# A change to a kernel

A Trainium2 kernel in raw Bass. Each change is traced through the code before it is run; then its result is given, and at the end why.

## The inputs

From the reference program:

~~~python
kernel_name = 'mk_vit_tower_cls_d1_tok_img1024_r4_9cdd1b'
~~~

The reference program's inputs, by name, type and shape:

~~~text
x: float32 [64, 3, 96, 96]
cls_tok: float32 [1, 1, 256]
L0_tok_pixel_masks: float32 [4, 1, 168, 168]
L0_tok_conv_w: float32 [256, 3, 14, 14]
L0_tok_class_emb: float32 [256]
L0_tok_la_ln_q_g: float32 [256]
L0_tok_la_ln_q_b: float32 [256]
L0_tok_la_wq: float32 [256, 256]
L0_tok_la_ln_kv_g: float32 [256]
L0_tok_la_ln_kv_b: float32 [256]
L0_tok_la_wkv: float32 [256, 512]
L0_tok_la_proj_w: float32 [256, 256]
L0_tok_la_proj_b: float32 [256]
L0_tok_ga_ln_q_g: float32 [256]
L0_tok_ga_ln_q_b: float32 [256]
L0_tok_ga_wq: float32 [256, 256]
L0_tok_ga_ln_kv_g: float32 [256]
L0_tok_ga_ln_kv_b: float32 [256]
L0_tok_ga_wkv: float32 [256, 512]
L0_tok_ga_proj_w: float32 [256, 256]
L0_tok_ga_proj_b: float32 [256]
L0_tok_mod_w: float32 [256, 256]
L0_tok_mod_b: float32 [256]
L0_attn_Wq: float32 [256, 128]
L0_attn_Wk: float32 [256, 32]
L0_attn_Wv: float32 [256, 64]
L0_attn_Wp: float32 [256, 256]
L0_attn_bp: float32 [256]
L0_ffn_gate_w: float32 [256, 8]
L0_ffn_gate_up_w: float32 [8, 256, 1024]
L0_ffn_down_w: float32 [8, 512, 256]
~~~

## The kernel

This version passes the check below. Parts that the changes do not touch are left out, as marked.

~~~python
from contextlib import ExitStack
import numpy as np
import concourse.bass as bass
import concourse.mybir as mybir
from concourse.alu_op_type import AluOpType as ALU
F32 = mybir.dt.float32
F32R = mybir.dt.float32r
ACT = mybir.ActivationFunctionType
AX = mybir.AxisListType
P = 128
B = 64
PATCH, GRID = 14, 6
KC = 3 * PATCH * PATCH
KCH = [(k * P, min(P, KC - k * P)) for k in range(-(-KC // P))]
C = 256
CC = C // P
NW = 9
TILES = 2 * NW
GT = 3
GROUPS = TILES // GT
HL, DL = 8, 32
T = 6
# ... lines 23 to 27 left out
RT = 3
ROWS = RT * P
EPS = 1e-5
HI, LO = 0, 1
PRODUCTS = [(HI, HI), (HI, LO), (LO, HI)]
# ... lines 33 to 41 left out
VSTEPS = 5
# ... lines 43 to 58 left out
NTOK = (T - 1) * B + 1
# ... lines 60 to 64 left out
ROW_TOKEN, ROW_WEIGHT, ROW = C, C + 1, C + 2
RING = 3
ROW_RING = 6
# ... lines 68 to 74 stand in the diff
        out[name] = (at, width)
        at += width
# ... lines 77 to 83 left out
CON_W, CON_N = columns([("ident", P), ("alibi", PAIRS * HS), ("headmask", CC * HL), ("expand", C),
                        ("earlier", E * E), ("later", E * E)])
BIAS_W, BIAS_N = columns([("proj_b", C), ("mod_b", C), ("bp", C)])
# ... lines 87 to 103 stand in the diff
LOAD_OF = (0, 1, 2, 2, 3)
CONV_BANK = [*range(EARLY * GT)] + [(i + 1) % 2 for i in range(EARLY * GT, TILES)]
WARM = 8
FILLS = [
# ... lines 108 to 119 stand in the diff
SPLIT_N = max(2 * 2 * len(KCH) * GT * P + 2 * len(KCH) * C + 2 * 2 * CC * GT * P + 2 * CC * 2 * C,
              2 * FQ * 2 * FFN_A + 2 * CC * ROWS + 2 * 2 * 2 * C + 2 * ROWS + RT * GATHERED * P + 2 * RT * C)
def tower_kernel(nc, xa, xb, conv_w, tok_w, att_w, consts, biases, rows, ffn_w, out):
    ctx = ExitStack()
    with ctx:
        def sb(name, shape, dt=F32):
            return ctx.enter_context(nc.sbuf_tensor(name, shape, dt))
        def sem(name):
            return ctx.enter_context(nc.semaphore(name))
# ... lines 129 to 145 left out
        rstd = sb("rstd", [P, len(LNS), GT])
# ... lines 147 to 149 left out
        kv_rows = sb("kv_rows", [P, 3, NW, C])
        keys = kv_rows[:, 0, :, :]
        sc = sb("sc", [P, 2, NW, HL])
# ... lines 153 to 159 left out
        lor = sb("lor", [P, 2, C])
        loT = sb("loT", [P, 2, CC, P])
        gwvc = sb("gwvc", [P, CC, C])
# ... lines 163 to 230 left out
        red, redb, rednorm, q_rows, redsum = carve(window[:, :], *[(2, C)] * 5)
        vprod = sb("vprod", [P, NW, C])
# ... lines 233 to 237 left out
        xs, cws, lns, wkvs = carve(split[:, :], (2, 2, len(KCH) * GT * P), (2, len(KCH), C),
# ... lines 239 to 242 left out
        (hT,) = carve(tok[:, 0:CC * 3 * C], (T, CC, 2, B))
# ... lines 244 to 266 left out
        bank = [ctx.enter_context(nc.psum_tensor(f"bank{i}", [P, 512], F32)) for i in range(8)]
# ... lines 268 to 285 left out
        filled = [sem(f"filled{i}") for i in range(8)]
        drained = [sem(f"drained{i}") for i in range(8)]
# ... lines 288 to 297 left out
        x_in = [sem(f"x_in{g}") for g in range(GROUPS)]
# ... lines 299 to 303 left out
        stats_done, moments_done, veps_done, nmr_done = sem("stats_done"), sem("moments_done"), sem("veps_done"), sem("nmr_done")
        rstd_done, normed_done, act_normed = sem("rstd_done"), sem("normed_done"), sem("act_normed")
        redb_done = sem("redb_done")
        sum_step = sem("sum_step")
        vprod_step = sem("vprod_step")
        pool_values, dve_values = sem("pool_values"), sem("dve_values")
        soft_step = sem("soft_step")
        key_step = sem("key_step")
        exp_done = sem("exp_done")
# ... lines 313 to 318 stand in the diff
        gwv_scaled, vsum_step = sem("gwv_scaled"), sem("vsum_step")
        att_step, aexp_done = [sem(f"att_step{k}") for k in range(3)], [sem(f"aexp_done{k}") for k in range(3)]
# ... lines 321 to 335 left out
        def wait_route(eng, name):
            eng.wait_ge(route_step, ROUTE.index(name) + 1)
        def wait_free(eng, b, name):
            n = FILLS[b].index(name)
            if n:
                eng.wait_ge(drained[b], n)
        def wait_full(eng, b, name):
            eng.wait_ge(filled[b], FILLS[b].index(name) + 1)
        def wait_copied(eng, b, name):
            eng.wait_ge(drained[b], FILLS[b].index(name) + 1)
# ... lines 346 to 472 left out
        def _(pe):
            def conv(i):
# ... lines 475 to 488 left out
            def early_products(g, k, ms):
                n = KCH[k][1]
                for m in ms:
                    px, pw = PRODUCTS[m]
# ... lines 493 to 513 left out
            def turn(b, name, pieces):
# ... lines 515 to 532 left out
            def weight_mean():
# ... lines 534 to 538 left out
                mm.then_inc(filled[7], 1)
            def two_chunk(b, name, lhs, rhs):
# ... lines 541 to 543 left out
                mm.then_inc(filled[b], 1)
            def window_query_turn(wt):
                wait_normed(pe, f"red{wt}")
                turn(RED_BANK[wt], f"redT{wt}", [rednorm[:, wt, c * P:(c + 1) * P] for c in range(CC)])
# ... lines 548 to 550 left out
            def keys_values(i):
                g, j = divmod(i, GT)
                for c in range(CC):
                    wait_copied(pe, 2 + c, f"turn{g}")
                b = 4 + i % KV_BANKS
                wait_free(pe, b, f"kv{i}")
                for c in range(CC):
                    for m, (px, pw) in enumerate(PRODUCTS):
                        a, aw = (c * GT + j) * P, 2 * c * C
# ... lines 560 to 565 stand in the diff
                for c in range(CC):
                    mm = pe.transpose(bank[1][:, 2 * c:2 * c + 2], crow[0:2, c * P:(c + 1) * P], ident[0:2, 0:2])
                mm.then_inc(filled[1], 1)
            def class_query():
# ... lines 570 to 575 left out
                mm.then_inc(filled[1], 1)
            def class_keys():
# ... lines 578 to 583 left out
                mm.then_inc(filled[1], 1)
            def class_keys_mean():
                wait_free(pe, 1, "u_mean")
                for c in range(CC):
                    mm = pe.matmul(bank[1][:, 0:HL], mean_w[:, :], u[:, c, :], start=(c == 0), stop=(c == CC - 1))
                mm.then_inc(filled[1], 1)
            def class_values_mean():
                wait_free(pe, 7, "gwv_mean")
# ... lines 592 to 597 left out
                for c in range(CC):
                    mm = pe.matmul(bank[7][:, 0:C], mean_w[:, :], gwvc[:, c, :], start=(c == 0), stop=(c == CC - 1))
                mm.then_inc(filled[7], 1)
            def first_aggregate():
                pe.wait_ge(vsum_step, 2)
                for c in range(CC):
                    turn(c, "agg0", [vprod[:, 0, c * P:(c + 1) * P]])
            def summed_turn(out, piece, first, last):
                return pe.matmul(out, piece, ident, start=first, stop=last, is_transpose=True)
# ... lines 607 to 619 stand in the diff
                    wait_copied(pe, 3, "turn5")
                else:
                    wait_copied(pe, 5, f"kv{TILES - 1}")
                pe.matmul(bank[LO_BANK[wt]][:, 0:C], ident, redb[:, wt, :], start=True, stop=False)
            def local_rows(wt):
                for c in range(CC):
                    wait_copied(pe, c, f"agg{wt}")
                for c in range(CC):
                    mm = pe.matmul(bank[LO_BANK[wt]][:, 0:C], aggT[:, c, :], proj[:, c, :], start=False, stop=(c == CC - 1))
                mm.then_inc(lo_full, 1)
            def local_columns(wt):
                pe.wait_ge(lo_copied, wt + 1)
                turn(LOT_BANK[wt], f"loT{wt}", [lor[:, wt, c * P:(c + 1) * P] for c in range(CC)])
            def patch_begin(wt):
                wait_free(pe, ROW_BANK[wt], f"wp{wt}")
                pe.wait_ge(bias_in, 64)
                pe.matmul(bank[ROW_BANK[wt]][:, 0:C], ident, brow("mod_b"), start=True, stop=False)
            def patch_rows(wt):
                wait_copied(pe, LOT_BANK[wt], f"loT{wt}")
                for c in range(CC):
                    mm = pe.matmul(bank[ROW_BANK[wt]][:, 0:C], loT[:, wt, c, :], mod[:, c, :], start=False, stop=(c == CC - 1))
                mm.then_inc(h_full, 1)
            def global_scores(wt):
                wait_copied(pe, LOT_BANK[wt], f"loT{wt}")
                if wt == 0:
                    wait_copied(pe, 1, "u_mean")
                    pe.wait_ge(lo_copied, 1)
                for c in range(CC):
# ... lines 648 to 660 stand in the diff
                wait_free(pe, 1, "gagg")
                for m in range(CC):
                    for wt in range(2):
                        mm = pe.matmul(bank[1][:, m * B:(m + 1) * B], gprod[:, wt, m * P:(m + 1) * P], both_halves[:, :],
                                       start=(wt == 0), stop=(wt == 1))
                mm.then_inc(filled[1], 1)
            def class_begin():
                pe.wait_ge(lo_copied, 2)
                pe.wait_ge(base_done, 1)
                pe.matmul(bank[ROW_BANK[2]][:, 0:C], ident, base[:, :], start=True, stop=False)
            def class_rows():
                wait_copied(pe, 1, "gagg")
                for c in range(CC):
                    mm = pe.matmul(bank[ROW_BANK[2]][:, 0:C], gaggT[:, c, :], gproj[:, c, :], start=False, stop=(c == CC - 1))
# ... lines 675 to 681 stand in the diff
                    conv(i)
            def keys_values_group(g):
                for i in range(GT * g, GT * (g + 1)):
                    keys_values(i)
# ... lines 686 to 705 left out
            keys_values_group(2)
# ... lines 707 to 709 left out
            keys_values_group(3)
# ... lines 711 to 713 left out
            window_query(1)
            class_query()
# ... lines 716 to 722 stand in the diff
            def qkv(name, part=None):
                b, tokens = QKV[name]
                wait_free(pe, b, name)
                w = QW + KW + VW
                for n, t in enumerate(tokens):
                    if part in (None, n):
                        for c in range(CC):
                            mm = pe.matmul(bank[b][:, n * w:(n + 1) * w], hT[:, t, c, :, :].rearrange("p s b -> p (s b)"),
                                           wqkv[:, c, :], start=(c == 0), stop=(c == CC - 1))
                if part in (None, len(tokens) - 1):
                    mm.then_inc(filled[b], 1)
            def tile_qkv(j, name, part=None):
                wait_copied(pe, 2, f"in{j}")
                qkv(name, part)
            def turn_context(k, b):
# ... lines 738 to 742 left out
                mm.then_inc(filled[b], 1)
            def out_proj(j, copied):
# ... lines 745 to 751 left out
                mm.then_inc(filled[b], 1)
            def turn_mid(j, b):
                wait_normed(pe, f"mid{j}")
                turn(b, f"mid{j}", [midn[:, j, c * P:(c + 1) * P] for c in range(CC)])
            def router(j, b):
                wait_copied(pe, b, f"mid{j}")
                n = COL_TILES.index(j)
                for c in range(CC):
                    for m, (px, pw) in enumerate(PRODUCTS):
                        mm = pe.matmul(bank[2][:, j * GATE_COLS:(j + 1) * GATE_COLS], ms[:, px, c, n * P:(n + 1) * P],
                                       spread(gsplit[:, pw, c, :], 1, GATE_COPIES),
                                       start=(c == 0 and m == 0), stop=(c == CC - 1 and m == 2))
                return mm
# ... lines 765 to 800 stand in the diff
            wait_copied(pe, 0, "qkv0")
# ... lines 802 to 804 left out
            out_proj(0, [(3, "ctx0")])
# ... lines 806 to 811 left out
            out_proj(2, [(3, "ctx0"), (1, "ctx2")])
# ... lines 813 to 819 left out
            pe.wait_ge(drained[2], len(FILLS[2]))
# ... lines 821 to 971 left out
        def _(act):
# ... lines 973 to 995 left out
            def turned(g):
                if g >= 2:
                    i = GT * (g - 1) - 1
                    wait_full(act, 4 + i % KV_BANKS, f"kv{i}")
                for c in range(CC):
                    wait_full(act, 2 + c, f"turn{g}")
                    act.copy(lns[:, g % 2, HI, c * GT * P:(c + 1) * GT * P], bank[2 + c][:, 0:GT * P]).then_inc(turned_hi, 1)
            def two_pieces(b, name, dst, gain, shift):
                wait_full(act, b, name)
                affine(dst[:, 0, :], bank[b][:, 0:P], gain, shift, 0)
                affine(dst[:, 1, :], bank[b][:, P:2 * P], gain, shift, 1).then_inc(drained[b], 1)
            def query_copy(wt):
                b = QUERY_BANK[wt]
                wait_full(act, b, f"q{wt}")
                act.copy(q_rows[:, wt, :], bank[b][:, 0:C]).then_inc(drained[b], 1)
            def keys_values_copy(g, j=None):
                for i in range(GT * g, GT * (g + 1)) if j is None else (GT * g + j,):
                    wt, n = divmod(i, NW)
                    b = 4 + i % KV_BANKS
                    wait_full(act, b, f"kv{i}")
                    if i >= NW:
                        act.wait_ge(soft_step, 2 * ((i - NW) // GT + 1))
                    k = LNS.index(f"conv{g}")
# ... lines 1019 to 1024 stand in the diff
            def aggregate_copy(wt, c):
                wait_full(act, c, f"agg{wt}")
                wait_copied(act, 6, "bv")
                act.activation(aggT[:, c, :], bank[c][:, 0:P], ACT.Identity, bias=bv[:, c:c + 1]).then_inc(drained[c], 1)
            def normalise(dst, src, name):
                act.wait_ge(nmr_done, SHIFTED.index(name) + 1)
                k = LNS.index(name)
                return act.activation(dst, src, ACT.Identity, scale=rstd[:, k, 0:1], bias=nmr[:, k:k + 1])
            def in_normalise(j):
                normalise(inn[:, j, :], bank[ROW_BANK[j]][:, 0:C], f"in{j}").then_inc(act_normed, 1)
            def residual_copy(j):
# ... lines 1036 to 1038 left out
                act.copy(acc[:, j, :], bank[b][:, 0:C]).then_inc(drained[b], 1)
            def local_copy(wt):
                act.wait_ge(lo_full, wt + 1)
                act.copy(lor[:, wt, :], bank[LO_BANK[wt]][:, 0:C]).then_inc(lo_copied, 1)
            def h_copy(j):
                act.wait_ge(stats_done, LNS.index(f"in{j}") + 1)
                rows = slice(0 if j < 2 else B, P)
                act.copy(acc[rows, j, :], bank[ROW_BANK[j]][rows, 0:C]).then_inc(h_copied, 1)
            def class_values_scaled():
                act.wait_ge(tok_rest_in, 16)
                for c in range(CC):
                    ins = act.activation(gwvc[:, c, :], gwv[:, c, :], ACT.Identity, scale=w_tok("gkv_g")[:, c:c + 1])
                ins.then_inc(gwv_scaled, 1)
            def copy_pair(b, name, dst):
                wait_full(act, b, name)
                act.copy(dst[:, :, :].rearrange("p c n -> p (c n)"), bank[b][:, 0:2 * P]).then_inc(drained[b], 1)
# ... lines 1055 to 1092 left out
            keys_values_copy(2)
# ... lines 1094 to 1096 left out
            keys_values_copy(3)
            turned(5)
            two_pieces(0, "redT1", redT, "q_g", "q_b")
            keys_values_copy(4, 0)
            query_copy(1)
            keys_values_copy(4, 1)
            keys_values_copy(4, 2)
            wait_full(act, CONV_BANK[TILES - 1], f"conv{TILES - 1}")
# ... lines 1105 to 1111 stand in the diff
                for c in range(CC):
                    ins = act.copy(hT[:, t0:t1 + 1, c, :, :],
                                   spread(bank[2][:, c * P:(c + 1) * P].rearrange("p (t b) -> p t b", t=2), 2, 2))
                ins.then_inc(drained[2], 1)
            def qkv_copy(name):
                b, tokens = QKV[name]
                ts = slice(tokens[0], tokens[-1] + 1)
                wait_full(act, b, name)
                w = QW + KW + VW
                got = bank[b][:, 0:len(tokens) * w].rearrange("p (t n) -> p t n", n=w)
                act.copy(q6[0:B, ts, :], got[0:B, :, 0:QW // 2])
                act.copy(q6[B:P, ts, :], got[B:P, :, QW // 2:QW])
                act.copy(k6[:, ts, :, :], spread(got[:, :, QW:QW + KW], 2, 2))
                act.copy(v6[:, ts, :, :], spread(got[:, :, QW + KW:w], 2, 2)).then_inc(drained[b], 1)
            def attention_exp(k):
                act.wait_ge(att_step[k], 3)
                pairs = slice(PAIR_AT[k], PAIR_AT[k + 1])
                act.activation(p6[:, pairs, :], s6c[:, pairs, :], ACT.Exp, scale=DQ ** -0.5).then_inc(aexp_done[k], 1)
            def context_copy(k, b):
# ... lines 1131 to 1133 left out
                act.copy(ctxT[:, :, slots[0]:slots[-1] + 1, :].rearrange("p s t b -> p t s b"),
                         bank[b][:, 0:len(slots) * P].rearrange("p (t s b) -> p t s b", s=2, b=B)).then_inc(drained[b], 1)
            def experts_input_hi(j, b):
                n = COL_TILES.index(j)
                wait_full(act, b, f"mid{j}")
                act.copy(ms[:, HI, :, n * P:(n + 1) * P], bank[b][:, 0:2 * P].rearrange("p (c n) -> p c n", c=CC)).then_inc(m_hi, 1)
            def tile_weights_hi(s, piece):
# ... lines 1141 to 1143 left out
                    act.wait_ge(*((tile_a_used, FQ * (s - 2) + piece + 1) if s > 1 else (up_ready, piece + 1)))
                act.copy(tile_aws[s % 2][:, piece, HI, :].rearrange("p (q n) -> p q n", q=FQ),
# ... lines 1146 to 1164 stand in the diff
            for wt in range(2):
                k = LNS.index(f"pool{wt}")
# ... lines 1167 to 1181 stand in the diff
            attention_exp(1)
            tile_weights_hi(0, 2)
# ... lines 1184 to 1218 left out
            def out_hi(s):
# ... lines 1220 to 1223 left out
                act.activation(eo[:, s % 2, HI, :], bank[6][:, 0:C], ACT.Identity,
                               scale=xr[:, s % ROW_RING, ROW_WEIGHT:ROW_WEIGHT + 1]).then_inc(tile_out_hi, 1)
# ... lines 1226 to 1258 left out
        def _(pool):
# ... lines 1260 to 1281 left out
            def reciprocal_root(name, n, parts=P):
                k = LNS.index(name)
                pool.wait_ge(veps_done, k + 1)
                pool.tensor_tensor(rstd[0:parts, k, 0:n], veps[0:parts, k, 0:n], mhalf[0:parts, 0:n], ALU.pow).then_inc(rstd_done, 1)
            def negative_mean(name):
                k = LNS.index(name)
                pool.wait_ge(rstd_done, k + 1)
                pool.tensor_scalar(nmr[:, k:k + 1], mv[:, k, 0, 0:1], rstd[:, k, 0:1], -1.0, ALU.mult, ALU.mult).then_inc(nmr_done, 1)
# ... lines 1290 to 1344 left out
            def picked():
                wait_route(pool, "place")
                for j in range(RT):
                    ins = pool.tensor_scalar(onehot[:, j, 0, :], token_row[:, 1:P + 1], place[:, j, 0:1], None, ALU.is_equal)
                ins.then_inc(onehot_done, 1)
# ... lines 1350 to 1355 left out
            def way_back(s):
                wait_rows(pool, s)
                if s >= 2:
                    pool.wait_ge(given, s - 1)
# ... lines 1360 to 1366 stand in the diff
                pool.wait_ge(vsum_step, n - 1) if n > 1 else None
                pool.tensor_tensor(vprod[:, 0, :], vprod[:, 0, :], vprod[:, n, :], ALU.add).then_inc(vsum_step, 1)
# ... lines 1369 to 1391 stand in the diff
            pool.wait_ge(att_step[2], ATT)
            token_values(pool, 5, 0, SHARE).then_inc(pool_values, 1)
            pool.wait_ge(att_step[1], ATT)
            token_values(pool, 3, 0, SHARE).then_inc(pool_values, 1)
            reciprocal_root("mid0", 1)
            pool.tensor_copy(xrow[:, :, :, ROW_TOKEN], spread(token_of[:, :], 2, PICKS)).then_inc(rows_ready, 1)
            reciprocal_root("mid2", 1)
            reciprocal_root("mid1", 1)
# ... lines 1400 to 1418 left out
        def _(dve):
            def moments(name, rows, parts=P):
                k = LNS.index(name)
                for j, r in enumerate(rows):
                    ins = dve.bn_stats(stats[0:parts, j, :], r)
                ins.then_inc(stats_done, 1)
                dve.wait_ge(stats_done, k + 1)
                for j in range(len(rows)):
                    ins = dve.bn_aggr(mv[0:parts, k, j, :], stats[0:parts, j, :])
                ins.then_inc(moments_done, 1)
                dve.wait_ge(moments_done, k + 1)
                dve.tensor_scalar(veps[0:parts, k, 0:len(rows)], mv[0:parts, k, 0:len(rows), 1], EPS, None,
                                  ALU.add).then_inc(veps_done, 1)
            def normalise(name, rows, outs, parts=P):
                k = LNS.index(name)
                dve.wait_ge(rstd_done, k + 1)
                for j, (r, o) in enumerate(zip(rows, outs)):
                    ins = dve.tensor_scalar(o, r, mv[0:parts, k, j, 0:1], rstd[0:parts, k, j:j + 1], ALU.subtract, ALU.mult)
                if name in NORMED:
                    ins.then_inc(normed_done, 1)
                return ins
            def group_rows(g):
                wt, n = divmod(g * GT, NW)
                return [pe_rows[:, wt, n + j, :] for j in range(GT)]
            def group_moments(g):
                for i in range(GT * g, GT * (g + 1)):
                    wait_copied(dve, CONV_BANK[i], f"conv{i}")
                moments(f"conv{g}", group_rows(g))
            def window_mean(wt):
                dve.wait_ge(sum_step, NW * (wt + 1))
                moments(f"red{wt}", [red[:, wt, :]])
# ... lines 1450 to 1468 stand in the diff
                dve.tensor_reduce(sc[:, wt, ns, :], keys[:, ns, :].rearrange("p n (h d) -> p n h d", h=HL), AX.X,
                                  ALU.add).then_inc(soft_step, 1)
            def score_maximum(wt):
                dve.wait_ge(soft_step, SOFT * wt + 6)
                dve.tensor_reduce(smx[:, wt, :], sc[:, wt, :, :].rearrange("p n h -> p h n"), AX.X, ALU.max).then_inc(soft_step, 1)
                dve.wait_ge(soft_step, SOFT * wt + 7)
                dve.tensor_tensor(scs[:, wt, :, :], sc[:, wt, :, :], spread(smx[:, wt, :], 1, NW), ALU.subtract).then_inc(soft_step, 1)
            def window_weights(wt):
                dve.wait_ge(exp_done, wt + 1)
                dve.tensor_reduce(ssum[:, wt, :], pr[:, wt, :, :].rearrange("p n h -> p h n"), AX.X, ALU.add).then_inc(soft_step, 1)
                dve.wait_ge(soft_step, SOFT * wt + 9)
                dve.reciprocal(srec[:, wt, :], ssum[:, wt, :]).then_inc(soft_step, 1)
                dve.wait_ge(soft_step, SOFT * wt + 10)
                dve.tensor_tensor(pn[:, wt, :, :], pr[:, wt, :, :], spread(srec[:, wt, :], 1, NW), ALU.mult).then_inc(soft_step, 1)
            def value_products(wt, k):
                dve.wait_ge(soft_step, SOFT * (wt + 1))
# ... lines 1485 to 1490 stand in the diff
                value_sum(dve, k).then_inc(vprod_step, 1)
            def local_moments(wt):
# ... lines 1493 to 1499 stand in the diff
            def residual_moments(j):
                b = ROW_BANK[j]
                wait_full(dve, b, f"wp{j}")
                moments(f"mid{j}", [bank[b][:, 0:C]])
# ... lines 1504 to 1507 left out
            def tables():
# ... lines 1509 to 1515 left out
                dve.tensor_tensor(flat, earlier, later, ALU.add).then_inc(bound_step, 1)
                dve.wait_ge(bound_step, 1)
                dve.tensor_scalar(flat, flat, -3e38, 3e38, ALU.mult, ALU.add).then_inc(bound_step, 1)
                dve.wait_ge(bound_step, 2)
                dve.scalar_tensor_tensor(flat, later, 1.2e-38, flat, ALU.mult, ALU.add).then_inc(bound_step, 1)
# ... lines 1521 to 1537 left out
            def weights_scaled():
                wait_full(dve, 6, "bv")
                for c in range(CC):
                    cols = slice(2 * c * C, 2 * (c + 1) * C)
                    ins = dve.tensor_scalar(w_tok("wkv")[:, cols], w_tok("wkv")[:, cols], w_tok("kv_g")[:, c:c + 1], None, ALU.mult)
# ... lines 1543 to 1549 left out
            def weights_centred():
                wait_full(dve, 7, "wkv_mean")
                for c in range(CC):
                    w = w_tok("wkv")[:, 2 * c * C:2 * (c + 1) * C]
                    ins = dve.tensor_tensor(w, w, bank[7][:, :], ALU.subtract)
# ... lines 1555 to 1562 left out
            def class_values_centred():
                wait_full(dve, 7, "gwv_mean")
                dve.tensor_copy(bvg[:, :], bank[7][:, C:C + CC])
                for c in range(CC):
                    ins = dve.tensor_tensor(gwvc[:, c, :], gwvc[:, c, :], bank[7][:, 0:C], ALU.subtract)
# ... lines 1568 to 1606 left out
            dve.tensor_tensor(clsm[:, :], both_rows[:, 0, :], w_tok("gq_g"), ALU.mult).then_inc(drained[1], 1)
            wait_copied(dve, 1, "clsT")
            dve.tensor_tensor(clsT[:, :], clsm[:, :], w_tok("gq_b"), ALU.add).then_inc(cls_step, 1)
# ... lines 1610 to 1616 left out
            dve.tensor_scalar(gqc[:, :], bank[1][:, 0:CC], C ** -0.5, None, ALU.mult).then_inc(drained[1], 1)
            wait_copied(dve, 1, "gq")
            dve.tensor_tensor(gqblk[:, :, :], const("headmask").rearrange("p (c h) -> p c h", c=CC),
                              spread(gqc[:, :], 2, HL), ALU.mult).then_inc(cls_step, 1)
            window_scores(1, 0)
            window_scores(1, 1)
# ... lines 1623 to 1631 stand in the diff
                return i0, i1, slice(PAIR_AT[k], PAIR_AT[k + 1])
            def att_wait(k, n):
                dve.wait_ge(att_step[k], n)
            def att_dots(k):
                i0, i1, pairs = block_of(k)
                dve.wait_ge(qk_dve, QK_ORDER.index(k) + 1)
                dve.wait_ge(distances, 1)
                dve.tensor_reduce(s6[:, pairs, :].rearrange("p x h -> p (x h)"), qk[:, pairs, :, :].rearrange("p x h d -> p (x h) d"),
                                  AX.X, ALU.add).then_inc(att_step[k], 1)
# ... lines 1641 to 1649 left out
            def att_weights(k):
# ... lines 1651 to 1653 left out
                dve.tensor_reduce(d6[:, i0:i1, :], p6[:, pairs, :].rearrange("p (i j) h -> p i h j", j=i1), AX.X,
                                  ALU.add).then_inc(att_step[k], 1)
# ... lines 1656 to 1658 left out
                dve.tensor_tensor(p, p, spread(r6[:, i0:i1, :], 2, i1), ALU.mult).then_inc(att_step[k], 1)
            def values(i):
                token_values(dve, i).then_inc(dve_values, 1)
            def experts_input_lo(j, b):
                n = COL_TILES.index(j)
                dve.wait_ge(m_hi, MID_ORDER.index(j) + 1)
                dve.tensor_tensor(ms[:, LO, :, n * P:(n + 1) * P], bank[b][:, 0:2 * P].rearrange("p (c n) -> p c n", c=CC),
                                  ms[:, HI, :, n * P:(n + 1) * P].bitcast(F32), ALU.subtract).then_inc(drained[b], 1)
# ... lines 1667 to 1672 left out
            dve.tensor_tensor(uc[:, :, :], u[:, :, :], spread(bank[1][:, 0:HL], 1, CC), ALU.subtract).then_inc(drained[1], 1)
            window_weights(1)
# ... lines 1675 to 1684 stand in the diff
            wait_rstd(dve, "pool1")
            k = LNS.index("pool0")
            pair = rstd[:, k:LNS.index("pool1") + 1:LNS.index("pool1") - k, 0]
            gs = bank[3][:, 0:2 * HL].rearrange("p (w h) -> p w h", h=HL)
            scale = spread(pair, 2, HL)
            dve.tensor_tensor(gsc[:, 0:2, :], gs, scale, ALU.mult)
            dve.tensor_tensor(gsc[0:B, 2:4, :], gs[B:P], scale[B:P], ALU.mult)
            dve.tensor_tensor(gsc[B:P, 2:4, :], gs[0:B], scale[0:B], ALU.mult).then_inc(drained[3], 1)
            wait_copied(dve, 3, "gs")
            dve.tensor_reduce(gm[:, :], gsc[:, :, :].rearrange("p r h -> p h r"), AX.X, ALU.max).then_inc(gstep, 1)
# ... lines 1695 to 1697 left out
            dve.tensor_reduce(gsum[:, :], gexp[:, :, :].rearrange("p r h -> p h r"), AX.X, ALU.add).then_inc(gstep, 1)
# ... lines 1699 to 1702 left out
            dve.tensor_tensor(gatt[:, :, :], gexr[:, :, :], spread(grec[:, :], 1, 2), ALU.mult).then_inc(gstep, 1)
            wait_full(dve, 4, "gv")
# ... lines 1705 to 1717 stand in the diff
            att_scores(0)
            attention_products(dve, 1, ("qkv_cls", "qkv0", "qkv1")).then_inc(qk_dve, 1)
            att_weights(0)
            attention_products(dve, 2, ("qkv_pool", "qkv1")).then_inc(qk_dve, 1)
# ... lines 1722 to 1727 left out
            token_values(dve, 5, SHARE, T).then_inc(dve_values, 1)
# ... lines 1729 to 1926 left out
    put("earlier", np.tile((e[None, :] < e[:, None]).reshape(1, -1), (P, 1)))
# ... lines 1928 to 1937 left out
~~~

## The check

Each version is built for the chip and then run in the instruction-level simulator with its race detector on. The run must end, and the outputs must be finite and agree with the reference within bounds. A version can fail by a data race, a semaphore race, a deadlock, NaN or inf, wrong values, a read of memory that it has not written, or a refusal by the build. The simulator fills memory that was never written with NaN and refuses most reads of bytes that still belong to an earlier tile.

## Change 1, to the kernel above

~~~diff
--- before.py
+++ after.py
@@ -68,7 +68,7 @@
 SUM_BANK = {2: 4, 0: 7, 1: 2}
 GATE_COPIES = 512 // (RT * E)
 GATE_COLS = GATE_COPIES * E
-QKV = {"qkv_cls": (7, (0,)), "qkv0": (0, (1, 2)), "qkv1": (1, (3, 4)), "qkv_pool": (4, (5,))}
+QKV = {"qkv_cls": (3, (0,)), "qkv0": (0, (1, 2)), "qkv1": (1, (3, 4)), "qkv_pool": (4, (5,))}
 def columns(items):
     at, out = 0, {}
     for name, width in items:
@@ -87,17 +87,18 @@
 FFN_A, FFN_B = CC * 2 * P, C
 FFN_N = FQ * (FFN_A + FFN_B)
 LNS = ["conv0", "conv1", "conv2", "conv3", "red0", "conv4", "class", "conv5", "red1",
-       "pool0", "in0", "pool1", "in1", "in2", "mid0", "mid2", "mid1"]
+       "pool0", "pool1", "in0", "in2", "in1", "mid0", "mid2", "mid1"]
 NORMED = ["red0", "class", "red1", "in2", "mid0", "mid2", "mid1"]
 ACT_NORMED = ["in0", "in1"]
 SHIFTED = ACT_NORMED
 KV_BANKS = 4
 RED_BANK = (2, 0)
 QUERY_BANK = (3, 0)
-LOT_BANK = (2, 4)
+LOT_BANK = (2, 2)
 LO_BANK = (3, 5)
 ROW_BANK = (6, 7, 5)
 MID_ORDER = (0, 2, 1)
+ROW_ORDER = (0, 2, 1)
 EARLY = 2
 CHUNKED = 3
 FIRST_LOADS = ((0, 1), (1, 2), (2, 4))
@@ -108,12 +109,12 @@
     [f"conv{i}" for i in range(TILES) if CONV_BANK[i] == 0] + ["redT1", "q1", "agg0", "agg1", "qkv0"],
     [f"conv{i}" for i in range(TILES) if CONV_BANK[i] == 1] + ["clsT", "gq", "u", "agg0", "u_mean", "agg1", "gagg", "qkv1", "ctx2", "mid2"],
     [f"conv{i}" for i in range(TILES) if CONV_BANK[i] == 2] + ["turn0", "turn1", "turn2", "redT0", "turn3", "turn4", "turn5",
-                                                            "loT0", "in0", "in1", "in2"],
-    ["conv3", "turn0", "turn1", "turn2", "q0", "turn3", "turn4", "turn5", "gs", "ctx0", "mid0"],
-    ["conv4"] + [f"kv{i}" for i in range(0, TILES, KV_BANKS)] + ["loT1", "gv", "qkv_pool", "ctx1", "mid1"],
+                                                            "loT0", "loT1", "in0", "in2", "in1"],
+    ["conv3", "turn0", "turn1", "turn2", "q0", "turn3", "turn4", "turn5", "gs", "qkv_cls", "ctx0", "mid0"],
+    ["conv4"] + [f"kv{i}" for i in range(0, TILES, KV_BANKS)] + ["gv", "qkv_pool", "ctx1", "mid1"],
     ["conv5"] + [f"kv{i}" for i in range(1, TILES, KV_BANKS)] + ["wp2"],
     ["bv"] + [f"kv{i}" for i in range(2, TILES, KV_BANKS)] + ["wp0"],
-    ["wkv_mean", "gwv_mean"] + [f"kv{i}" for i in range(3, TILES, KV_BANKS)] + ["qkv_cls", "wp1"],
+    ["wkv_mean", "gwv_mean"] + [f"kv{i}" for i in range(3, TILES, KV_BANKS)] + ["wp1"],
 ]
 RAW_X = 3
 RAW_N = max(RAW_X * len(KCH) * GT * P + len(KCH) * C, 2 * FFN_N)
@@ -313,6 +314,7 @@
         cls_step = sem("cls_step")
         gexp_done, gstep = sem("gexp_done"), sem("gstep")
         tok_cols = sem("tok_cols")
+        last_keys_full, last_keys_copied = sem("last_keys_full"), sem("last_keys_copied")
         base_done, h_full, halves_done, distances = sem("base_done"), sem("h_full"), sem("halves_done"), sem("distances")
         lo_full, lo_copied = sem("lo_full"), sem("lo_copied")
         h_copied, residual_done = sem("h_copied"), sem("residual_done")
@@ -560,6 +562,25 @@
                         mm = pe.matmul(bank[b][:, :], lns[:, g % 2, px, a:a + P], wkvs[:, pw, aw:aw + 2 * C],
                                        start=(c == 0 and m == 0), stop=(c == CC - 1 and m == 2))
                 mm.then_inc(filled[b], 1)
+            def last_products(i, part):
+                g, j = divmod(i, GT)
+                b = 4 + i % KV_BANKS
+                for c in range(CC):
+                    for m, (px, pw) in enumerate(PRODUCTS):
+                        a, aw = (c * GT + j) * P, (2 * c + part) * C
+                        mm = pe.matmul(bank[b][:, part * C:(part + 1) * C], lns[:, g % 2, px, a:a + P], wkvs[:, pw, aw:aw + C],
+                                       start=(c == 0 and m == 0), stop=(c == CC - 1 and m == 2))
+                return mm
+            def last_keys():
+                for c in range(CC):
+                    wait_copied(pe, 2 + c, f"turn{GROUPS - 1}")
+                for i in range(TILES - GT, TILES):
+                    wait_free(pe, 4 + i % KV_BANKS, f"kv{i}")
+                    last_products(i, 0).then_inc(last_keys_full, 1)
+            def last_values(j):
+                i = TILES - GT + j
+                pe.wait_ge(last_keys_copied, j + 1)
+                last_products(i, 1).then_inc(filled[4 + i % KV_BANKS], 1)
             def class_column():
                 wait_normed(pe, "class")
                 wait_free(pe, 1, "clsT")
@@ -607,13 +628,15 @@
             def second_aggregate():
                 for c in range(CC):
                     wait_free(pe, c, "agg1")
-                for n in range(NW):
-                    if n % GT == 0:
-                        pe.wait_ge(vprod_step, VSTEPS + n // GT + 1)
-                    for c in range(CC):
-                        mm = summed_turn(bank[c][:, 0:P], vprod[:, n, c * P:(c + 1) * P], n == 0, n == NW - 1)
-                        if n == NW - 1:
-                            mm.then_inc(filled[c], 1)
+                for k in range(NW // GT):
+                    pe.wait_ge(vprod_step, VSTEPS + k + 1)
+                    for n in range(GT * k, GT * (k + 1)):
+                        for c in range(CC):
+                            mm = summed_turn(bank[c][:, 0:P], vprod[:, n, c * P:(c + 1) * P], n == 0, n == NW - 1)
+                            if n == NW - 1:
+                                mm.then_inc(filled[c], 1)
+                    if k == 0:
+                        global_scores(0)
             def local_begin(wt):
                 pe.wait_ge(redb_done, wt + 1)
                 if wt == 0:
@@ -648,13 +671,10 @@
                     mm = pe.matmul(bank[3][:, wt * HL:(wt + 1) * HL], loT[:, wt, c, :], uc[:, c, :], start=(c == 0), stop=(c == CC - 1))
                 if wt == 1:
                     mm.then_inc(filled[3], 1)
-            def global_values():
+            def global_value(wt, c):
                 wait_free(pe, 4, "gv")
                 wait_copied(pe, 7, "gwv_mean")
-                for wt in range(2):
-                    for c in range(CC):
-                        mm = pe.matmul(bank[4][:, wt * C:(wt + 1) * C], loT[:, wt, c, :], gwvc[:, c, :], start=(c == 0), stop=(c == CC - 1))
-                mm.then_inc(filled[4], 1)
+                return pe.matmul(bank[4][:, wt * C:(wt + 1) * C], loT[:, wt, c, :], gwvc[:, c, :], start=(c == 0), stop=(c == CC - 1))
             def global_aggregate():
                 wait_copied(pe, 4, "gv")
                 pe.wait_ge(halves_done, 1)
@@ -675,7 +695,7 @@
                 mm.then_inc(h_full, 1)
             def out_begin(j):
                 wait_normed(pe, f"in{j}")
-                pe.wait_ge(residual_done, j + 1)
+                pe.wait_ge(residual_done, ROW_ORDER.index(j) + 1)
                 pe.matmul(bank[ROW_BANK[j]][:, 0:C], ident, acc[:, j, :], start=True, stop=False)
             def conv_group(g):
                 for i in range(GT * g, GT * (g + 1)):
@@ -716,7 +736,14 @@
             keys_values(GT * 4 + 1)
             keys_values(GT * 4 + 2)
             class_keys()
-            keys_values_group(5)
+            last_keys()
+            first_aggregate()
+            last_values(0)
+            local_begin(0)
+            last_values(1)
+            class_keys_mean()
+            local_rows(0)
+            last_values(2)
             def turn_in(j):
                 wait_normed(pe, f"in{j}")
                 turn(2, f"in{j}", [inn[:, j, c * P:(c + 1) * P] for c in range(CC)])
@@ -765,36 +792,33 @@
             def keep_clock(b, n):
                 for _ in range(n):
                     pe.matmul(bank[b][:, 0:C], ident, wp[:, 0, :], start=True, stop=True)
-            first_aggregate()
-            local_begin(0)
-            class_keys_mean()
-            local_rows(0)
             local_columns(0)
+            second_aggregate()
+            local_begin(1)
+            local_rows(1)
+            global_value(0, 0)
+            local_columns(1)
+            global_value(0, 1)
+            global_scores(1)
             patch_begin(0)
             patch_rows(0)
-            global_scores(0)
+            for c in range(CC):
+                mm = global_value(1, c)
+            mm.then_inc(filled[4], 1)
+            patch_begin(1)
+            global_aggregate()
+            class_begin()
+            class_rows()
+            patch_rows(1)
+            turn_in(0)
+            tile_qkv(0, "qkv0")
             pe.wait_ge(att_in, 16)
             pe.wait_ge(tok_cols, 1)
             qkv("qkv_cls")
-            second_aggregate()
-            local_begin(1)
-            local_rows(1)
-            turn_in(0)
-            local_columns(1)
-            patch_begin(1)
-            global_scores(1)
-            patch_rows(1)
-            global_values()
-            tile_qkv(0, "qkv0", 0)
-            global_aggregate()
-            class_begin()
-            class_rows()
+            turn_in(2)
+            tile_qkv(2, "qkv_pool")
             turn_in(1)
-            tile_qkv(0, "qkv0", 1)
-            tile_qkv(1, "qkv1", 0)
-            turn_in(2)
-            tile_qkv(1, "qkv1", 1)
-            tile_qkv(2, "qkv_pool")
+            tile_qkv(1, "qkv1")
             out_begin(0)
             out_begin(1)
             out_begin(2)
@@ -1019,6 +1043,22 @@
                     act.wait_ge(rstd_done, k + 1)
                     act.activation(kv_rows[:, 0:wt + 2:wt + 1, n, :], bank[b][:, :].rearrange("p (k c) -> p k c", k=2),
                                    ACT.Identity, scale=rstd[:, k, i - GT * g:i - GT * g + 1]).then_inc(drained[b], 1)
+            def last_copy(j, part, done):
+                i = TILES - GT + j
+                b, n = 4 + i % KV_BANKS, NW - GT + j
+                k = LNS.index(f"conv{GROUPS - 1}")
+                act.activation(kv_rows[:, 2 * part, n, :], bank[b][:, part * C:(part + 1) * C], ACT.Identity,
+                               scale=rstd[:, k, j:j + 1]).then_inc(done, 1)
+            def last_keys_copy():
+                act.wait_ge(soft_step, 2 * (NW // GT))
+                act.wait_ge(rstd_done, LNS.index(f"conv{GROUPS - 1}") + 1)
+                for j in range(GT):
+                    act.wait_ge(last_keys_full, j + 1)
+                    last_copy(j, 0, last_keys_copied)
+            def last_values_copy(j):
+                i = TILES - GT + j
+                wait_full(act, 4 + i % KV_BANKS, f"kv{i}")
+                last_copy(j, 1, drained[4 + i % KV_BANKS])
             def conv_copies(g):
                 for i in range(GT * g, GT * (g + 1)):
                     conv_copy(i)
@@ -1105,7 +1145,7 @@
             weights_hi(0)
             act.wait_ge(att_in, 16)
             act.copy(hT[:, 0, :, :, :].rearrange("p c s b -> p c (s b)"), spread(tokT[:, :], 2, P)).then_inc(tok_cols, 1)
-            keys_values_copy(5)
+            last_keys_copy()
             def hT_copy(j):
                 t0, t1 = TOKENS[j]
                 wait_full(act, 2, f"in{j}")
@@ -1146,19 +1186,18 @@
                          a_ring[ring(s)][:, :, piece * P:(piece + 1) * P]).then_inc(tile_a_hi, 1)
             for c in range(CC):
                 aggregate_copy(0, c)
+            last_values_copy(0)
+            last_values_copy(1)
             window_exp(1)
             local_copy(0)
+            last_values_copy(2)
             copy_pair(LOT_BANK[0], "loT0", loT[:, 0, :, :])
             weights_hi(1)
             weights_hi(2)
+            aggregate_copy(1, 0)
             act.copy(gsplit[:, HI, :, :], gate).then_inc(gate_hi, 1)
-            qkv_copy("qkv_cls")
-            h_copy(0)
-            aggregate_copy(1, 0)
-            in_normalise(0)
             local_copy(1)
             copy_pair(LOT_BANK[1], "loT1", loT[:, 1, :, :])
-            hT_copy(0)
             act.wait_ge(gstep, 2)
             act.activation(gexp[:, :, :], gsc[:, :, :], ACT.Exp).then_inc(gexp_done, 1)
             act.wait_ge(gexp_done, 1)
@@ -1167,15 +1206,19 @@
                 ins = act.activation(gexr[:, wt, :], gexp[:, wt, :], ACT.Identity, scale=rstd[:, k, 0:1])
             ins.then_inc(gexp_done, 1)
             weights_hi(3)
+            h_copy(0)
+            in_normalise(0)
+            hT_copy(0)
+            h_copy(2)
+            qkv_copy("qkv0")
+            qkv_copy("qkv_cls")
             h_copy(1)
             in_normalise(1)
-            h_copy(2)
+            copy_pair(2, "in2", hT[:, T - 1, :, :, :].rearrange("p c s b -> p c (s b)"))
             hT_copy(1)
-            qkv_copy("qkv0")
-            copy_pair(2, "in2", hT[:, T - 1, :, :, :].rearrange("p c s b -> p c (s b)"))
+            qkv_copy("qkv_pool")
             qkv_copy("qkv1")
             attention_exp(0)
-            qkv_copy("qkv_pool")
             tile_weights_hi(0, 0)
             attention_exp(2)
             tile_weights_hi(0, 1)
@@ -1360,7 +1403,7 @@
                 pool.tensor_scalar(back[:, s % 2, :], token_row[:, :], xr[:, s % ROW_RING, ROW_TOKEN:ROW_TOKEN + 1], None,
                                    ALU.is_equal).then_inc(back_done, 1)
             def residual(j):
-                pool.wait_ge(h_copied, j + 1)
+                pool.wait_ge(h_copied, ROW_ORDER.index(j) + 1)
                 pool.tensor_tensor(acc[:, j, :], acc[:, j, :], brow("bp"), ALU.add).then_inc(residual_done, 1)
             pool.wait_ge(vprod_step, VSTEPS)
             for n in range(1, GT):
@@ -1369,23 +1412,23 @@
             pool.tensor_copy(acc[0:B, 2, :], clsb[0:B, :])
             wait_full(pool, 4 + (TILES - 1) % KV_BANKS, f"kv{TILES - 1}")
             reciprocal_root("pool0", 1)
-            reciprocal_root("in0", 1)
-            negative_mean("in0")
-            residual(0)
             reciprocal_root("pool1", 1)
             for q in range(GT):
                 weights_lo(q)
+            reciprocal_root("in0", 1)
+            negative_mean("in0")
             pool.wait_ge(gate_hi, 1)
             pool.tensor_tensor(gsplit[:, LO, :, :], gate, gsplit[:, HI, :, :].bitcast(F32), ALU.subtract).then_inc(gate_split, 1)
             wait_full(pool, 1, "agg1")
             pool.tensor_scalar(qk[:, :, :, DQ], const("alibi").rearrange("p (x h) -> p x h", h=HS), DQ ** 0.5, None,
                                ALU.mult).then_inc(distances, 1)
+            reciprocal_root("in2", 1)
             reciprocal_root("in1", 1)
             negative_mean("in1")
+            residual(0)
+            residual(2)
             residual(1)
             weights_lo(3)
-            reciprocal_root("in2", 1)
-            residual(2)
             pool.wait_ge(att_step[0], ATT)
             for t in (1, 2, 0):
                 values(t)
@@ -1450,19 +1493,14 @@
                 if wt:
                     window_weights(0)
                 normalise(f"red{wt}", [red[:, wt, :]], [rednorm[:, wt, :]])
-            def position_scores(n):
-                i = NW + n
-                wait_copied(dve, 4 + i % KV_BANKS, f"kv{i}")
-                dve.tensor_tensor(keys[:, n, :], keys[:, n, :], q_rows[:, 1, :], ALU.mult).then_inc(key_step, 1)
-                dve.wait_ge(key_step, n - 2 * GT + 1)
-                ins = dve.tensor_reduce(sc[:, 1, n, :], keys[:, n, :].rearrange("p (h d) -> p h d", h=HL), AX.X, ALU.add)
-                if n >= NW - 2:
-                    ins.then_inc(soft_step, 1)
             def window_scores(wt, k):
                 ns = slice(GT * k, GT * (k + 1))
                 step = SOFT * wt + 2 * k
-                for i in range(NW * wt + GT * k, NW * wt + GT * (k + 1)):
-                    wait_copied(dve, 4 + i % KV_BANKS, f"kv{i}")
+                if wt and k == NW // GT - 1:
+                    dve.wait_ge(last_keys_copied, GT)
+                else:
+                    for i in range(NW * wt + GT * k, NW * wt + GT * (k + 1)):
+                        wait_copied(dve, 4 + i % KV_BANKS, f"kv{i}")
                 wait_copied(dve, QUERY_BANK[wt], f"q{wt}")
                 dve.tensor_tensor(keys[:, ns, :], keys[:, ns, :], spread(q_rows[:, wt, :], 1, GT), ALU.mult).then_inc(soft_step, 1)
                 dve.wait_ge(soft_step, step + 1)
@@ -1485,6 +1523,8 @@
                 if wt:
                     for c in range(CC):
                         wait_full(dve, c, "agg0")
+                    for j in range(GT if k == NW // GT - 1 else 0):
+                        wait_copied(dve, 4 + (TILES - GT + j) % KV_BANKS, f"kv{TILES - GT + j}")
                 value_product(dve, wt, k).then_inc(vprod_step, 1)
             def value_sums(wt, k, step):
                 dve.wait_ge(vprod_step, step)
@@ -1493,7 +1533,7 @@
                 dve.wait_ge(lo_copied, wt + 1)
                 moments(f"pool{wt}", [lor[:, wt, :]])
             def row_moments(j):
-                dve.wait_ge(h_full, j + 1)
+                dve.wait_ge(h_full, ROW_ORDER.index(j) + 1)
                 moments(f"in{j}", [bank[ROW_BANK[j]][:, 0:C]])
             def mid_normalise(j):
                 normalise(f"mid{j}", [bank[ROW_BANK[j]][:, 0:C]], [midn[:, j, :]])
@@ -1623,9 +1663,7 @@
             wait_full(dve, 1, "u")
             dve.tensor_tensor(u[:, :, :], bank[1][:, 0:CC * HL].rearrange("p (c h) -> p c h", c=CC),
                               spread(w_tok("gkv_g"), 2, HL), ALU.mult).then_inc(drained[1], 1)
-            position_scores(2 * GT)
-            position_scores(2 * GT + 1)
-            position_scores(2 * GT + 2)
+            window_scores(1, 2)
             score_maximum(1)
             def block_of(k):
                 i0, i1 = BLOCKS[k]
@@ -1675,10 +1713,9 @@
             value_products(1, 0)
             value_products(1, 1)
             value_products(1, 2)
-            local_moments(0)
-            row_moments(0)
             wait_full(dve, 1, "agg1")
             dve.tensor_scalar(aggT[:, 1, :], bank[1][:, 0:P], bv[:, 1:2], None, ALU.add).then_inc(drained[1], 1)
+            local_moments(0)
             local_moments(1)
             repeat_table()
             wait_full(dve, 3, "gs")
@@ -1705,13 +1742,14 @@
             dve.wait_ge(gstep, 5)
             dve.tensor_tensor(gprod[:, :, :].rearrange("p w (h d) -> p (w h) d", d=DL), bank[4][:, :].rearrange("p (x d) -> p x d", d=DL),
                               spread(gatt[:, :, :].rearrange("p w h -> p (w h)"), 2, DL), ALU.mult).then_inc(drained[4], 1)
-            row_moments(1)
+            row_moments(0)
             wait_full(dve, 1, "gagg")
             dve.tensor_tensor(gaggT[:, :, :].rearrange("p c (s b) -> p c s b", s=2),
                               spread(bank[1][:, 0:CC * B].rearrange("p (c b) -> p c b", c=CC), 2, 2),
                               spread(spread(bvg[:, :], 2, 2), 3, B), ALU.add).then_inc(drained[1], 1)
             row_moments(2)
-            dve.wait_ge(h_copied, RT)
+            row_moments(1)
+            dve.wait_ge(h_copied, ROW_ORDER.index(2) + 1)
             normalise("in2", [bank[ROW_BANK[2]][:, 0:C]], [inn[:, 2, :]])
             attention_products(dve, 0, ("qkv_cls", "qkv0")).then_inc(qk_dve, 1)
             att_dots(0)
~~~

### Trace

1. Diff, hunk by hunk.
- QKV: `qkv_cls` moves from bank 7 to bank 3.
- LNS tail becomes pool0, pool1, in0, in2, in1. LOT_BANK becomes (2, 2). `ROW_ORDER = (0, 2, 1)` is new.
- FILLS: bank 2 gains loT1 and reorders in0, in2, in1; bank 3 gains qkv_cls after gs; bank 4 loses loT1; bank 7 loses qkv_cls.
- Two semaphores are added: `last_keys_full`, `last_keys_copied`.
- PE: `last_products`, `last_keys`, `last_values` split group 5 into key and value halves; `second_aggregate` calls `global_scores(0)`; `global_value(wt, c)` is piecewise; `out_begin` uses ROW_ORDER; the main order is rewritten.
- ACT: `last_copy` and its callers; a new order of copies.
- Pool: new order of roots and residuals.
- DVE: `position_scores` is removed, `window_scores(1, 2)` replaces it, waits are added in `value_products`, and row moments run 0, 2, 1.

2. Split products. Tiles 15, 16, 17 use banks 7, 4, 5. `last_products(i, 0)` writes columns 0:256 with a0 and aw=(2c)C; part 1 writes 256:512 with aw=(2c+1)C. The full product used columns 2cC to 2(c+1)C, so the halves agree. Does the second `start=True` spoil the keys? The Trainium skill says first_mm clears the bank's has_written bits and not data; the key group is complete by then. Could PE write a bank that ACT still reads? `pe.wait_ge(last_keys_copied, j + 1)` precedes each value half, so ACT has finished that tile's key read. The reverse, ACT reading early, is held by `last_keys_full`, and for values by the kv fill.

3. Destination of `last_copy`. For wt=1 the old slice `0:3:2` gave rows 0 and 2; `2 * part` gives 0 and 2, n = 6, 7, 8. The key slots were used by window 0. The old wait for i=15..17 was 2*(6//3+1)=6; `2 * (NW // GT)` is 6. The conv5 rstd wait is present once before the loop and covers the later value copies on the same engine.

4. soft_step count. The removed `position_scores` incremented twice in all (n=7, 8). `window_scores(1, 2)` increments at its product and its reduction, SOFT+5 and SOFT+6. `score_maximum` waits SOFT+6. Its key inputs are held by `last_keys_copied` ≥ 3, and the q1 wait remains. The value half is not covered by that; `value_products(1, 2)` now waits for kv15, kv16 and kv17 copied before reading row 2. `key_step` is incremented no more; no printed wait uses it now.

5. Does the early part deadlock? PE: last_keys, first_aggregate, last_values(0), local_begin(0), last_values(1), class_keys_mean, local_rows(0), last_values(2). ACT: last_keys_copy, aggregate_copy(0, both), last_values_copy(0), (1), window_exp(1), local_copy(0), last_values_copy(2).
first_aggregate needs vsum_step 2, which Pool gives before its `kv17` wait. window_exp needs score_maximum(1), which needs only keys. class_keys_mean needs agg0 drained on bank 1, done by ACT earlier. local_copy(0) needs local_rows(0), which needs agg0 copied and `redb_done` ≥ 1. The redb writer is left out. In Pool's printed tail after the kv17 wait it does not stand, and DVE before u_mean depends on no kv17 value. No cycle shows.

6. Does anything overwrite `lns` or `wkvs` now that kv17 ends later? Pool's `weights_lo` stands after `wait_full(... kv17)`. ACT's `weights_hi(1)` stands after last_values_copy(2); `weights_hi(0)` keeps its place before the group's copies. aggT is written earlier relative to kv17; its declaration is left out, though SPLIT_N's second sum has no aggT-sized term. The DMA waits are left out too.

7. second_aggregate. After k=0 (n=0..2), `global_scores(0)` writes bank 3 columns 0:8 while banks 0 and 1 hold open groups. Different banks, so their bits stand. It waits for loT0 copied, u_mean copied and `lo_copied` 1. u_mean's drain is DVE's uc, before window_weights(1). loT0 is copied by ACT after local_copy(0), independent of PE's later steps. Does the wait for k=1 suffer? vprod_step comes from DVE, which waits for kv copies only; ACT supplies them before loT0.

8. Bank 2. PE fills loT0, loT1, in0, in2, in1; ACT drains copy_pair loT0, loT1, hT_copy(0), copy_pair in2, hT_copy(1). This matches FILLS. Bank 3: gs (DVE drains), then qkv_cls, whose `wait_free` demands gs drained. Bank 4: kv16, gv, qkv_pool; global_value waits kv16 drained. Bank 7: kv15 then wp1; patch_begin(1) waits kv15 drained. Bank 5: local_begin(1) waits kv17 copied, class_begin waits lo_copied 2.

9. global_value order. (0,0) and (0,1) surround local_columns(1), which writes bank 2. loT[:,0] was awaited in global_scores(0), loT[:,1] in global_scores(1), before global_value(1, c). The wt=1 start clears bits after group 0 is complete.

10. LNS order. DVE moments: pool0 (9), pool1 (10), in0 (11), in2 (12), in1 (13). Pool's roots run in the same order, negative means in0 then in1 as in SHIFTED. `pair` becomes a slice with step 1 holding two columns. NORMED keeps red1, in2, mid0.

11. Row order. h_full: patch_rows(0)=1, class_rows=2, patch_rows(1)=3; `row_moments` awaits 1, 2, 3 for 0, 2, 1. ACT's h_copy is 0, 2, 1, and residual is 0, 2, 1. `h_copy` waits for stats_done, keeping ACT off a bank DVE reads. DVE's in2 normalise now waits h_copied 2, which includes h_copy(2) on bank 5; later h_copy(1) is bank 7. out_begin(1) waits residual 3 and out_begin(2) residual 2.

12. Moved read: `tile_qkv(0, "qkv0")` and class_rows now precede `pe.wait_ge(att_in, 16)`. Can wqkv be unloaded? qkv0 waits in0 copied, incremented by ACT's hT_copy(0); ACT passed `act.wait_ge(att_in, 16)` before last_keys_copy. The load is therefore ordered through ACT. class_rows waits gagg, which rests on gprod, gstep and ACT's gexp_done, likewise after att_in.

13. Late cycle check. ACT: h_copy(0), in0, hT_copy(0), h_copy(2), qkv0, qkv_cls, h_copy(1), in1, in2, hT_copy(1), qkv_pool, qkv1. PE: in0, qkv0, qkv_cls, in2, qkv_pool, in1, qkv1. The copy of in2 needs DVE's in2 normalise, which needs h_copied 2, already given. in_normalise(1) needs Pool's in1 root from row_moments(1), which needs only patch_rows(1). turn_in(1) needs in2 drained, earlier on ACT. Pool's residual(1) needs h_copy(1), which does not wait on Pool's residuals. All proceed.

14. Weighing. No fault was found in printed lines; open points are the left-out aliasing and DMA waits. The riskiest new access is qkv0's read of wqkv before PE's own att_in wait, closed by ACT's att_in wait ahead of hT_copy(0). The forecast is a pass.

Verdict before the run: it passes the check (chance of passing: 80 in 100).

### Result

The version passed the check.

## Why change 1 passed

A near version failed with a data race:

~~~text
PsumBankConflict: PSUM bank conflict (core 0): PE WRITE(bank7) and the earlier Activation READ(bank7) both use PSUM bank 7, partitions 0-31, and nothing orders them: the earlier instruction is Activation instruction #85 and engine PE is only synchronized with Activation instructions through #82.
Prior Instruction I-1890 : ACT Activation wait:S[last_keys_full]>=1 out=[dt.float32@kv_rows_set+1536:[[6912, 128], [1, 256]]] in=[dt.float32@bank7_set:[[512, 128], [1, 256]], 0, dt.float32@rstd_set+21:[[51, 128], [1, 1]], 0] func=ActivationFunctionType.Identity  update:S[last_keys_copied]++1
[cut]
~~~

From that version to this one:

~~~diff
--- before.py
+++ after.py
@@ -580,4 +580,5 @@
             def last_values(j):
                 i = TILES - GT + j
+                pe.wait_ge(last_keys_copied, j + 1)
                 last_products(i, 1).then_inc(filled[4 + i % KV_BANKS], 1)
             def class_column():
@@ -686,5 +687,4 @@
             def class_begin():
                 pe.wait_ge(lo_copied, 2)
-                pe.wait_ge(stats_done, LNS.index("pool1") + 1)
                 pe.wait_ge(base_done, 1)
                 pe.matmul(bank[ROW_BANK[2]][:, 0:C], ident, base[:, :], start=True, stop=False)
@@ -1531,6 +1531,6 @@
                 value_sum(dve, k).then_inc(vprod_step, 1)
             def local_moments(wt):
-                dve.wait_ge(lo_full, wt + 1)
-                moments(f"pool{wt}", [bank[LO_BANK[wt]][:, 0:C]])
+                dve.wait_ge(lo_copied, wt + 1)
+                moments(f"pool{wt}", [lor[:, wt, :]])
             def row_moments(j):
                 dve.wait_ge(h_full, ROW_ORDER.index(j) + 1)
@@ -1750,4 +1750,5 @@
             row_moments(2)
             row_moments(1)
+            dve.wait_ge(h_copied, ROW_ORDER.index(2) + 1)
             normalise("in2", [bank[ROW_BANK[2]][:, 0:C]], [inn[:, 2, :]])
             attention_products(dve, 0, ("qkv_cls", "qkv0")).then_inc(qk_dve, 1)
~~~

The riskiest place is the split of the last three tiles. `last_products(i, 1)` writes columns 256 to 511 of a bank whose columns 0 to 255 hold keys that ACT still has to copy. `pe.wait_ge(last_keys_copied, j + 1)` in `last_values` puts each value half after that tile's key copy.

The near version lacks that line, and its message names the pair. The ACT read waits `last_keys_full` ≥ 1, reads 256 columns of bank 7, writes `kv_rows` at 1536 = 6 × 256 and increments `last_keys_copied`. That is `last_copy(0, 0, last_keys_copied)`: tile 15, bank 4 + 15 % 4 = 7, position 6. The PE write is not named by instruction; it is likely the value half of `last_values(0)`. Without the wait PE knew ACT only through #82, while the read is #85. `first_aggregate`, in between, waits on `vsum_step` and on banks 0 and 1, not on this copy.

Disjoint columns do not help. The PSUM page's rule is that two engines must not access one bank × quadrant at once, and the message applies it by bank and partitions. The kernel before the change wrote both halves in `keys_values` before `filled` rose, and ACT read afterwards.

On a chip. No chip run of this version is shown, and a pass in the simulator leaves that open.

The trace in hindsight. Step 2 decided it: it asked whether PE could write a bank that ACT still reads, and closed that with the line the near version lacks.

Step 7 is false in "which waits for kv copies only": `value_products` also waits `soft_step` at `SOFT * (wt + 1)` and, for window 1, `agg0` full in banks 0 and 1. The conclusion stands, since `window_exp(1)` and `agg0` precede what PE awaits there.

Step 14 names the `wqkv` read as riskiest, though the step 2 access was the one that broke. The pass settles for the simulator the doubts over left-out lines in steps 5 and 6: the `redb_done` writer, aliasing and DMA waits.

To carry over. When one PSUM fill is split so that another engine drains the first half before the second is written, check that each second write waits for that tile's drain; disjoint columns of the bank do not make the two accesses safe.
